# A change to a kernel

A Trainium2 kernel in raw Bass. Each change is traced through the code before it is run; then its result is given, and at the end why.

## The inputs

From the reference program:

~~~python
kernel_name = 'mk_gnn_ffn_d2_gnn_r16_ba2c1b'
~~~

The reference program's inputs, by name, type and shape:

~~~text
x: float32 [3125, 512]
src: int32 [50000]
dst: int32 [50000]
L0_gnn_Ws: float32 [8, 512, 64]
L0_gnn_Wb: float32 [8, 64]
L0_gnn_a_w: float32 [8, 128]
L0_gnn_a_b: float32 [8]
L0_ffn_Wr: float32 [512, 8]
L0_ffn_W1: float32 [8, 512, 128]
L0_ffn_b1: float32 [8, 128]
L0_ffn_W2: float32 [8, 128, 512]
L0_ffn_b2: float32 [8, 512]
L1_gnn_W_l: float32 [512, 512]
L1_gnn_W_r: float32 [512, 512]
L1_gnn_b: float32 [512]
L1_ffn_gate_w: float32 [64, 512]
L1_ffn_w1: float32 [64, 512, 256]
L1_ffn_w3: float32 [64, 512, 256]
L1_ffn_w2: float32 [64, 256, 512]
L1_ffn_sw1: float32 [512, 512]
L1_ffn_sw3: float32 [512, 512]
L1_ffn_sw2: float32 [512, 512]
~~~

## The kernel

This version passes the check below. Parts that the changes do not touch are left out, as marked.

~~~python
from contextlib import ExitStack
import numpy as np
import concourse.bass as bass
from concourse import mybir
ALU = mybir.AluOpType
ACT = mybir.ActivationFunctionType
AX = mybir.AxisListType
F32 = mybir.dt.float32
BF16 = mybir.dt.bfloat16
I32 = mybir.dt.int32
U32 = mybir.dt.uint32
ds = bass.ds
P = 128
N = 3125
D = 512
KT = D // P
NT = -(-N // P)
NP = NT * P
# ... lines 19 to 33 left out
EXW = H0 + 1
EPS = 1e-5
E0, F0, CAP0 = 8, 128, 256
E1, F1, TOP, CAP1 = 64, 256, 2, 1024
ROUTE_SCALE = 2.5
NOV = (N * TOP) // P
NI1 = E1 + NOV
assert NI1 <= P and NET % EC == 0 and ER <= P and NET * P >= E
def pairs(eng, count, body):
    for u in range(2):
        body(u, 0, u)
    with eng.Fori(1, count // 2) as k:
        for u in range(2):
# ... lines 47 to 52 stand in the diff
def last(n):
    return isinstance(n, int) and n == NT - 1
class Chain:
    def __init__(self, eng, sem, base=0):
        self.eng, self.sem, self.base, self.n = eng, sem, base, 0
    def __call__(self, ins):
        self.n += 1
        ins.then_inc(self.sem, 1)
        self.eng.wait_ge(self.sem, self.base + self.n)
class Phase:
    def __init__(self, nc, name):
# ... lines 64 to 69 left out
    def sb(self, name, shape, dt=F32):
        return self.ctx.enter_context(self.nc.sbuf_tensor(f"{self.name}_{name}", shape, dt))
    def ps(self, name, shape, dt=F32):
        return self.ctx.enter_context(self.nc.psum_tensor(f"{self.name}_{name}", shape, dt))
    def sem(self, name):
        s = self.ctx.enter_context(self.nc.semaphore(f"{self.name}_{name}"))
        self.sems.append(s.num)
        return s
    def gather_sem(self, name):
        return self.nc.alloc_semaphore(f"{self.name}_{name}")
# ... lines 80 to 83 left out
                def _(g):
                    for n in sorted(counted):
                        if n - 1 not in counted:
                            end = n
                            while end in counted:
                                end += 1
                            g.sem_clear(range(n, end))
# ... lines 91 to 96 left out
class Norm:
    def __init__(self, p, nc):
        self.nc = nc
        self.st = p.sb("ln_st", [P, 6])
        self.mv = p.sb("ln_mv", [P, 2])
        self.sd = p.sb("ln_sd", [P, 2])
        self.junk = p.sb("ln_junk", [P, 1])
# ... lines 104 to 106 left out
    def vector(self, v, n, x, out, done):
        ch, vv = Chain(v, self.chain, n * 3), self.nc.vector
# ... lines 109 to 111 left out
        vv.tensor_scalar(self.sd[:, 0:1], self.mv[:, 1:2], EPS, None, ALU.add).then_inc(self.var, 1)
        v.wait_ge(self.root, n + 1)
        ch(vv.reciprocal(self.sd[:, 1:2], self.sd[:, 1:2]))
        vv.tensor_scalar(out, x, self.mv[:, 0:1], self.sd[:, 1:2], ALU.subtract, ALU.mult).then_inc(done, 1)
# ... lines 116 to 118 left out
def build(nc, a, out, stop):
    dram = lambda name, shape, dt=F32: nc.dram_tensor(name, shape, dt, kind="Internal").ap()
# ... lines 121 to 124 left out
    xmid = dram("xmid", [NP, D])
    tab1 = dram("tab1", [NP, D + E0])
    sid = dram("sid", [E0, CAP0], I32)
    tab2 = dram("tab2", [NP, D])
    tab3 = dram("tab3", [NP, D])
    xsh = dram("xsh", [NP, D])
    ys = dram("ys", [NI1 * P, D])
    with ExitStack() as top:
        sb = lambda name, shape, dt=F32: top.enter_context(nc.sbuf_tensor(name, shape, dt))
        K = Shared()
        K.ident = sb("ident", [P, P])
        K.iota = sb("iota", [P, P])
        K.ones = sb("ones", [P, P])
        K.part = sb("part", [P, 1])
        K.src = sb("src_of_item", [P, NIT * SUP], I32)
        K.rel = sb("rel_of_item", [P, NIT * SUP])
        K.blk = sb("blk_of_item", [1, NIT], I32)
        K.junk = sb("junk", [P, D])
        K.xsup = sb("xsup", [1, NX], I32)
        phase_project(nc, K, a, tab0, tabs, esrc, edst)
        phase_tables(nc, K, esrc, edst)
        with nc.sbuf_tensor("acc", [P, NT, D + EXW], F32) as acc:
            with nc.sbuf_tensor("ex", [P, NIT * SUP, EXW], F32) as ex:
                phase_scores(nc, K, tab0, tabs, edst, ex)
                phase_aggregate(nc, K, "g0", tab0, ROW, ex, acc)
            with nc.sbuf_tensor("logits0", [P, NT, E0], F32) as lg:
                phase_attend(nc, K, a, acc, xmid, tab1, lg)
                phase_route0(nc, K, lg, tab1, sid)
        phase_experts0(nc, K, a, tab1, sid, xmid)
        if stop == 2:
            return phase_copy(nc, K, xmid, out)
        phase_norm2(nc, K, xmid, tab2)
# ... lines 157 to 163 stand in the diff
        K.ovf = sb("ovf", [1, P], I32)
        K.nov = sb("nov", [1, 1], I32)
        K.pair = sb("pair_slot", [P, NT, TOP], I32)
        K.gate = sb("pair_gate", [P, NT, TOP])
        with nc.sbuf_tensor("scores1", [P, NT, E1], F32) as sc:
            phase_shared(nc, K, a, xmid, tab3, xsh, sc)
            phase_route1(nc, K, sc)
        phase_experts1(nc, K, a, tab3, ys)
        phase_combine(nc, K, xsh, ys, out)
def phase_project(nc, K, a, tab0, tabs, esrc, edst):
    with Phase(nc, "pj") as p:
        w = p.sb("w", [P, KT, D + 2 * H0])
        aw = p.sb("aw", [P, H0, 2 * HD])
        prod = p.sb("prod", [P, D])
# ... lines 178 to 181 left out
        xt = p.sb("xt", [P, 2, D])
        xn = p.sb("xn", [P, 2, D])
# ... lines 184 to 187 left out
        psT = [p.ps(f"psT{u}", [P, D]) for u in range(2)]
# ... lines 189 to 192 left out
        wl = p.sem("wl")
# ... lines 194 to 196 left out
        xl = [p.sem(f"xl{u}") for u in range(2)]
        normed = p.sem("normed")
        turned = p.sem("turned")
# ... lines 200 to 203 left out
        vch = p.sem("vch")
# ... lines 205 to 207 left out
        def _(g):
            nc.gpsimd.memset(K.ident[:], 0.0).then_inc(idz, 1)
# ... lines 210 to 220 left out
        def _(s):
# ... lines 222 to 228 left out
            def load(n, k, u):
                wait(s, normed, n - 1)
                rows = TAIL if last(n) else P
                src = a["x"][n * P:N, :] if last(n) else a["x"][ds(n * P, P), :]
                s.dma_start(xt[0:rows, u, :], src).then_inc(xl[u], 16)
            pairs(s, NT, load)
        @b.scalar
        def _(c):
# ... lines 237 to 249 left out
            def step(n, k, u):
                if not last(n):
                    ln.scalar(c, n + 1)
                c.wait_ge(turned, n + 1)
                nc.scalar.activation(xnT[:, u, :], psT[u][:], ACT.Copy).then_inc(turned_sb, 1)
                if not (isinstance(n, int) and n == 0):
                    store(n - 1, k + u - 1, 1 - u)
# ... lines 257 to 282 left out
        def _(v):
# ... lines 284 to 307 left out
            def step(n, k, u):
                if not last(n):
                    norm(n + 1, k + u, 1 - u)
                evacuate(n, k, u)
            norm(0, 0, 0)
            pairs(v, NT, step)
def phase_tables(nc, K, esrc, edst):
    with Phase(nc, "tb") as p:
# ... lines 316 to 333 left out
        psX = p.ps("psX", [P, D])
        psY = p.ps("psY", [P, D])
# ... lines 336 to 339 left out
        turned = p.sem("turned")
        gat = p.gather_sem("gat")
        xin = p.sem("xin")
        vch = p.sem("vch")
# ... lines 344 to 349 left out
        def _(s):
            s.dma_start(rowi[:, 0], tiles(flat(esrc))).then_inc(ld, 16)
            s.dma_start(rowi[:, 1], tiles(flat(edst)[SUP * P:SUP * P + ESLOT])).then_inc(ld, 16)
            with nc.allow_non_contiguous_dma(reason="one word per super tile"):
                s.dma_start(b0i[:], edst[1:1 + NSUP, 0:1].rearrange("s o -> o s")).then_inc(ld, 16)
        @b.gpsimd
        def _(g):
            nc.gpsimd.iota(xlow[:], [[0, 1]], base=P, channel_multiplier=P,
                           allow_small_or_imprecise_dtypes=True).then_inc(lowr, 1)
            g.wait_ge(xin, 1)
            g.indirect_dma_start(xi[:, 0, :], None, esrc, bass.IndirectOffsetOnAxis(xsti[:, 2:3], 0)).then_inc(gat, 16)
            g.indirect_dma_start(xi[:, 1, :], None, edst, bass.IndirectOffsetOnAxis(xsti[:, 3:4], 0)).then_inc(gat, 16)
            g.wait_ge(gat, 32)
# ... lines 363 to 425 left out
def phase_scores(nc, K, tab0, tabs, edst, ex):
    NI = NIT * SUP
    with Phase(nc, "sc") as p:
# ... lines 429 to 447 left out
        psT = [p.ps(f"psT{u}", [P, D]) for u in range(2)]
# ... lines 449 to 457 left out
        def _(s):
            s.dma_start(tT[:], tab0[:, D + H0:ROW].rearrange("(t p) h -> p t h", p=P)).then_inc(ld, 16)
            for j in range(3):
                s.dma_start(di[:, j], tiles(flat(edst)[SUP * P - 1 + j:SUP * P - 1 + j + ESLOT])).then_inc(ld, 16)
        @b.gpsimd
        def _(g):
            for j in range(NET):
                g.indirect_dma_start(S[:, j, :], None, tabs,
                                     bass.IndirectOffsetOnAxis(K.src[:, j:j + 1], 0)).then_inc(got, 16)
            g.wait_ge(got, 16 * NET)
# ... lines 468 to 553 left out
            def step(n, k, u):
                if not isinstance(n, int) or n < NIT - 1:
                    onehot(n + 1, k, 1 - u)
                tcopy(n, k, u)
# ... lines 558 to 609 left out
GQ = 4
def phase_aggregate(nc, K, name, table, row, ex, acc):
    with Phase(nc, name) as p:
# ... lines 613 to 617 left out
        got = [p.gather_sem(f"got{q}") for q in range(GQ)]
# ... lines 619 to 658 left out
        def _(v):
# ... lines 660 to 683 left out
            def step(n, k, q):
                if not isinstance(n, int) or n < NIT - 1:
                    prep(n + 1, k + (q + 1) // GQ, (q + 1) % GQ)
                add(n, k, q)
# ... lines 688 to 695 left out
        def _(s):
            s.dma_start(out, src[0:N]).then_inc(d, 16)
            s.wait_ge(d, 16)
# ... lines 699 to 702 left out
def phase_attend(nc, K, a, acc, xmid, tab1, lg):
    with Phase(nc, "at") as p:
        wr = p.sb("wr", [P, KT, E0])
        xt = p.sb("xt", [P, 2, D])
        x1 = p.sb("x1", [P, 2, D])
        den = p.sb("den", [P, NT, H0])
        xn = p.sb("xn", [P, 2, D])
        xnT = p.sb("xnT", [P, 2, D])
        psT = [p.ps(f"psT{u}", [P, D]) for u in range(2)]
        psL = [p.ps(f"psL{u}", [P, D]) for u in range(2)]
        ln = Norm(p, nc)
        wl = p.sem("wl"); normed = p.sem("normed"); turned = p.sem("turned"); copied = p.sem("copied")
        prod = p.sem("prod"); read = p.sem("read"); vch = p.sem("vch"); dch = p.sem("dch")
        xl = [p.sem(f"xl{u}") for u in range(2)]
        st = [p.sem(f"st{u}") for u in range(2)]
        b = p.block(K.counted)
        @b.sync
        def _(s):
            s.dma_start(wr[:], a["L0_ffn_Wr"].rearrange("(kt p) e -> p kt e", p=P)).then_inc(wl, 16)
            def load(n, k, u):
                wait(s, normed, n - 1)
                s.dma_start(xt[0:rows_of(n), u, :], tile_rows(a["x"], n)).then_inc(xl[u], 16)
            pairs(s, NT, load)
        @b.scalar
        def _(c):
            def step(n, k, u):
                ln.scalar(c, n)
                c.wait_ge(normed, n + 1)
                c.dma_start(xmid[ds(n * P, P), :], x1[:, u, :]).then_inc(st[u], 16)
                c.dma_start(tab1[ds(n * P, P), 0:D], xn[:, u, :]).then_inc(st[u], 16)
                c.wait_ge(turned, n + 1)
                nc.scalar.activation(xnT[:, u, :], psT[u][:], ACT.Copy).then_inc(copied, 1)
# ... lines 735 to 753 left out
        def _(v):
# ... lines 755 to 769 left out
            def step(n, k, u):
                if not last(n):
                    norm(n + 1, k + u, 1 - u)
                v.wait_ge(prod, n + 1)
                vv.tensor_scalar(lg[:, ds(n, 1), :].rearrange("p o e -> p (o e)"), psL[u][:, 0:E0], 0.0, None,
                                 ALU.add).then_inc(read, 1)
# ... lines 776 to 778 left out
def phase_route0(nc, K, lg, tab1, sid):
# ... lines 780 to 782 left out
    with Phase(nc, "r0") as p:
# ... lines 784 to 809 left out
        ps = [p.ps(f"ps{u}", [P, D]) for u in range(4)]
# ... lines 811 to 815 left out
        def _(g):
            nc.gpsimd.affine_select(out=tri[:], in_=K.ones[:], compare_op=ALU.is_gt, fill=0.0, base=0,
                                    pattern=[[1, P]], channel_multiplier=-1).then_inc(g1, 1)
            nc.gpsimd.iota(tio[:], [[1, NT]], base=0, channel_multiplier=0,
                           allow_small_or_imprecise_dtypes=True).then_inc(g1, 1)
        @b.sync
        def _(s):
            s.wait_ge(dd, 1)
            s.dma_start(tab1[:, D:D + E0].rearrange("(t p) e -> p t e", p=P), v_[:]).then_inc(st, 16)
            s.wait_ge(dd, 2)
            s.dma_start(sid.rearrange("e (a b) -> a e b", b=S), idi[:]).then_inc(st, 16)
            s.wait_ge(st, 32)
        @b.scalar
        def _(c):
            c.wait_ge(ex, 1)
            nc.scalar.activation(v_[:], v_[:], ACT.Exp).then_inc(xe, 1)
        flat = lambda t: t[:].rearrange("p t e -> p (t e)")
        @b.tensor
        def _(t):
# ... lines 835 to 841 left out
            def count(n, k, u):
# ... lines 843 to 861 left out
        def _(v):
# ... lines 863 to 889 left out
            def step(n, k, u):
# ... lines 891 to 937 left out
def phase_experts0(nc, K, a, tab1, sid, xmid):
# ... lines 939 to 941 left out
    with Phase(nc, "e0") as p:
# ... lines 943 to 945 left out
        w2 = p.sb("w2", [F0, E0, D])
        b1 = p.sb("b1", [F0, E0])
        b2 = p.sb("b2", [P, E0, D])
        xT = p.sb("xT", [P, 2, KT, CAP0])
        hT = p.sb("hT", [F0, 2, CAP0])
        y = p.sb("y", [P, 2, HC, D])
        psT = [p.ps(f"psT{u}", [P, D]) for u in range(4)]
        psH = [p.ps(f"psH{u}", [P, D]) for u in range(2)]
        psY = [p.ps(f"psY{u}", [P, D]) for u in range(2)]
        il = p.sem("il"); wl = p.sem("wl"); got = p.gather_sem("got"); turned = p.sem("turned"); cop = p.sem("cop")
        hd = p.sem("hd"); act = p.sem("act"); yd = p.sem("yd"); yb = p.sem("yb"); yr = p.sem("yr"); sca = p.gather_sem("sca")
# ... lines 957 to 984 left out
        def _(t):
# ... lines 986 to 988 left out
            for e in range(E0):
# ... lines 990 to 1003 left out
                for c in range(HC):
                    wait(t, yb, HC * e + c - 1)
                    tens.matmul(psY[c][:], hT[:, u, c * P:(c + 1) * P], w2[:, e, :],
                                start=True, stop=True).then_inc(yd, 1)
        @b.scalar
        def _(c_):
            for e in range(E0):
                u = e % 2
                for c in range(HC):
                    c_.wait_ge(turned, HC * e + c + 1)
                    wait(c_, hd, e - 1)
                    nc.scalar.activation(xT[:, u, :, c * P:(c + 1) * P],
                                         psT[2 * u + c][:].rearrange("p (k t) -> p k t", k=KT), ACT.Copy).then_inc(cop, 1)
                c_.wait_ge(hd, e + 1)
                wait(c_, yd, HC * (e - 1))
                nc.scalar.activation(hT[:, u, :], psH[u][:, 0:CAP0], ACT.Gelu, bias=b1[:, e:e + 1]).then_inc(act, 1)
# ... lines 1020 to 1025 left out
        def _(v):
            for e in range(E0):
                for c in range(HC):
                    v.wait_ge(yd, HC * e + c + 1)
                    wait(v, sca, 16 * HC * (e - 1))
                    nc.vector.tensor_tensor(y[:, e % 2, c, :], psY[c][:], b2[:, e, :], ALU.add).then_inc(yb, 1)
def phase_norm2(nc, K, xmid, tab2):
    with Phase(nc, "n2") as p:
        xt = p.sb("xt", [P, 2, D])
        xn = p.sb("xn", [P, 2, D])
        ln = Norm(p, nc)
        normed = p.sem("normed")
        xl = [p.sem(f"xl{u}") for u in range(2)]
        st = [p.sem(f"st{u}") for u in range(2)]
        b = p.block(K.counted)
        @b.sync
        def _(s):
            def load(n, k, u):
                wait(s, normed, n - 1)
                s.dma_start(xt[:, u, :], xmid[ds(n * P, P), :]).then_inc(xl[u], 16)
            pairs(s, NT, load)
        @b.scalar
        def _(c):
            def step(n, k, u):
                ln.scalar(c, n)
                c.wait_ge(normed, n + 1)
                c.dma_start(tab2[ds(n * P, P), :], xn[:, u, :]).then_inc(st[u], 16)
            pairs(c, NT, step)
            for u in range(2):
                c.wait_ge(st[u], 16 * ((NT + 1 - u) // 2))
        @b.vector
        def _(v):
            def step(n, k, u):
                v.wait_ge(xl[u], k * 16 + 16)
# ... lines 1060 to 1066 stand in the diff
        deg = p.sb("deg", [P, NT, 1])
        xt = p.sb("xt", [P, 2, D])
        xn = p.sb("xn", [P, 2, 2, D])
        xT = p.sb("xT", [P, 2, 2 * KT, P])
# ... lines 1071 to 1076 stand in the diff
        psT = [p.ps(f"psT{u}", [P, D]) for u in range(4)]
# ... lines 1078 to 1084 stand in the diff
        b = p.block(K.counted)
        @b.sync
        def _(s):
            s.dma_start(w[:, 0:KT], a["L1_gnn_W_l"].rearrange("(k p) d -> p k d", p=P)).then_inc(wl, 16)
            s.dma_start(w[:, KT:], a["L1_gnn_W_r"].rearrange("(k p) d -> p k d", p=P)).then_inc(wl, 16)
            s.dma_start(bb[:], a["L1_gnn_b"].partition_broadcast(P)).then_inc(wl, 16)
            def load(n, k, u):
                wait(s, turned, n - 1)
# ... lines 1093 to 1113 stand in the diff
                c.wait_ge(st[u], 16 * ((NT + 1 - u) // 2))
# ... lines 1115 to 1134 stand in the diff
            d = Chain(v, dch)
# ... lines 1136 to 1163 stand in the diff
def phase_shared(nc, K, a, xmid, tab3, xsh, sc):
    with Phase(nc, "sh") as p:
        w13 = p.sb("w13", [P, 2, KT, D])
        w2 = p.sb("w2", [P, KT, D])
        gw = p.sb("gw", [E1, D])
        gT = p.sb("gT", [P, KT, E1])
        xt = p.sb("xt", [P, 3, D])
        xn = p.sb("xn", [P, 2, D])
        xT = p.sb("xT", [P, 2, KT, P])
        sg = p.sb("sg", [P, 2, D])
        hh = p.sb("hh", [P, 2, D])
        hT = p.sb("hT", [P, 2, KT, P])
        z = p.sb("z", [P, 2, D])
        psT = p.ps("psT", [P, D])
        psU = p.ps("psU", [P, D])
# ... lines 1179 to 1181 left out
        psY = p.ps("psY", [P, D])
        wl = p.sem("wl"); nd = p.sem("nd"); turned = p.sem("turned"); cop = p.sem("cop"); ab = p.sem("ab")
        sgd = p.sem("sgd"); hd = p.sem("hd"); ht = p.sem("ht"); hc = p.sem("hc"); yd = p.sem("yd"); zd = p.sem("zd")
        scd = p.sem("scd"); gt = p.sem("gt"); gc = p.sem("gc"); vch = p.sem("vch")
        xl = [p.sem(f"xl{u}") for u in range(2)]
# ... lines 1187 to 1190 left out
        def _(s):
            s.dma_start(gw[:], a["L1_ffn_gate_w"]).then_inc(wl, 16)
            for j, nm in enumerate(("L1_ffn_sw1", "L1_ffn_sw3")):
                s.dma_start(w13[:, j], a[nm].rearrange("(k p) d -> p k d", p=P)).then_inc(wl, 16)
            s.dma_start(w2[:], a["L1_ffn_sw2"].rearrange("(k p) d -> p k d", p=P)).then_inc(wl, 16)
            def load(n, k, u):
                wait(s, zd, n - 1)
                s.dma_start(xt[:, u, :], xmid[ds(n * P, P), :]).then_inc(xl[u], 16)
            pairs(s, NT, load)
        @b.scalar
        def _(c):
            c.wait_ge(gt, 1)
            nc.scalar.activation(gT[:], psG[:, 0:KT * E1].rearrange("p (k e) -> p k e", k=KT), ACT.Copy).then_inc(gc, 1)
            def step(n, k, u):
                c.wait_ge(nd, n + 1)
                c.dma_start(tab3[ds(n * P, P), :], xn[:, u, :]).then_inc(sn[u], 16)
                c.wait_ge(turned, n + 1)
                nc.scalar.activation(xT[:, u], psT[:].rearrange("p (k t) -> p k t", k=KT), ACT.Copy).then_inc(cop, 1)
                c.wait_ge(ab, n + 1)
                wait(c, hd, n - 1)
                nc.scalar.activation(sg[:, u, :], psA[u][:], ACT.Sigmoid)
                nc.scalar.activation(sc[:, ds(n, 1), :].rearrange("p o e -> p (o e)"), psG[:, 0:E1],
                                     ACT.Sigmoid).then_inc(sgd, 1)
                c.wait_ge(ht, n + 1)
                nc.scalar.activation(hT[:, u], psU[:].rearrange("p (k t) -> p k t", k=KT), ACT.Copy).then_inc(hc, 1)
# ... lines 1216 to 1218 left out
            c.wait_ge(sgd, NT)
# ... lines 1220 to 1223 left out
        def _(t):
# ... lines 1225 to 1230 left out
            def up(n, k, u):
# ... lines 1232 to 1253 left out
            def step(n, k, u):
                up(n, k, u)
                down(n, k, u)
            pairs(t, NT, step)
        @b.vector
        def _(v):
            vv = nc.vector
            def norm(n, k, u):
                v.wait_ge(xl[u], k * 16 + 16)
                wait(v, sn[u], k * 16)
                mean = K.mv[:, ds(n, 1), 0:1].rearrange("p o d -> p (o d)")
                rstd = K.mv[:, ds(n, 1), 1:2].rearrange("p o d -> p (o d)")
                vv.tensor_scalar(xn[:, u, :], xt[:, u, :], mean, rstd, ALU.subtract, ALU.mult).then_inc(nd, 1)
            def step(n, k, u):
# ... lines 1268 to 1279 left out
def phase_route1(nc, K, sc):
# ... lines 1281 to 1283 left out
    with Phase(nc, "r1") as p:
# ... lines 1285 to 1291 left out
        within = p.sb("within", [P, NT, E1])
# ... lines 1293 to 1298 left out
        ovi = p.sb("ovi", [P, E1])
        ovx = p.sb("ovx", [P, E1])
# ... lines 1301 to 1306 left out
        item = p.sb("item", [P, NT, TOP])
# ... lines 1308 to 1316 left out
        ps = [p.ps(f"ps{u}", [P, D]) for u in range(4)]
        psI = p.ps("psI", [P, D])
        psT = p.ps("psT", [P, D])
# ... lines 1320 to 1323 left out
        def _(g):
            nc.gpsimd.affine_select(out=tri[:], in_=K.ones[:], compare_op=ALU.is_gt, fill=0.0, base=0,
                                    pattern=[[1, P]], channel_multiplier=-1).then_inc(g1, 1)
            nc.gpsimd.iota(tio[:], [[1, NT], [0, TOP]], base=0, channel_multiplier=0,
                           allow_small_or_imprecise_dtypes=True).then_inc(g1, 1)
        @b.tensor
        def _(t):
# ... lines 1331 to 1353 left out
            tens.transpose(psT[:, 0:NI1], idf[:], K.ident[0:NI1, 0:NI1]).then_inc(vt, 1)
        @b.vector
        def _(v):
# ... lines 1357 to 1381 left out
            for c in range(CH):
                v.wait_ge(vt, 1 + c)
                vv.tensor_copy(within[:, c * TC:(c + 1) * TC, :].rearrange("p t e -> p (t e)"), ps[0][:, 0:TC * E1])
                vv.tensor_copy(tot[:, :, c * TC:(c + 1) * TC],
                               ps[1][:, 0:TC * E1].rearrange("p (t e) -> p e t", e=E1)).then_inc(tv, 1)
            v.wait_ge(tv, CH + 1)
            fl = lambda t: t[:].rearrange("p e t -> p (e t)")
            ch(vv.tensor_tensor_scan(fl(inc), fl(keep), fl(tot), 0.0, ALU.mult, ALU.add))
            ch(vv.tensor_scalar(n_e[:], inc[:, :, NT - 1], float(CAP1), None, ALU.min))
            ch(vv.tensor_tensor(inc[:], inc[:], tot[:], ALU.subtract))
            ch(vv.tensor_tensor(within[:], within[:], inc[:].rearrange("p e t -> p t e"), ALU.add))
            ch(vv.tensor_scalar(n_e[:], n_e[:], -1.0, None, ALU.add))
            ch(vv.tensor_copy(ni[:, 0], n_e[:]))
            ch(vv.tensor_single_scalar(ni[:, 1], ni[:, 0], 7, ALU.arith_shift_right))
# ... lines 1396 to 1403 stand in the diff
            v.wait_ge(vt, CH + 1)
            ch(vv.tensor_copy(K.ovf[:], ps[2][0:1, 0:P]))
            for k in range(TOP):
                ch(vv.tensor_tensor(both[:], oh[:, k], within[:], ALU.mult))
                ch(vv.tensor_reduce(pos[:, :, k], both[:], AX.X, ALU.add))
                ch(vv.tensor_tensor(both[:], oh[:, k], ovx[:].unsqueeze(1).to_broadcast([P, NT, E1]), ALU.mult))
                ch(vv.tensor_reduce(ovb[:, :, k], both[:], AX.X, ALU.add))
            ch(vv.tensor_copy(qi[:, 0], pos[:]))
            ch(vv.tensor_single_scalar(qi[:, 1], qi[:, 0], 7, ALU.arith_shift_right))
            ch(vv.tensor_single_scalar(qi[:, 2], qi[:, 0], P - 1, ALU.bitwise_and))
# ... lines 1414 to 1416 left out
            ch(vv.tensor_scalar(tmp[:], tmp[:], float(E1 - 1), None, ALU.add))
            ch(vv.tensor_tensor(tmp[:], tmp[:], exf[:], ALU.subtract))
            ch(vv.tensor_tensor(tmp[:], tmp[:], far[:], ALU.mult))
            ch(vv.tensor_tensor(item[:], tmp[:], exf[:], ALU.add))
            ch(vv.tensor_scalar(valid[:], pos[:], float(CAP1), None, ALU.is_lt))
            ch(vv.tensor_scalar(tmp[:], item[:], float(P), None, ALU.mult))
            ch(vv.tensor_tensor(tmp[:], tmp[:], qf[:, 1], ALU.add))
            ch(vv.tensor_tensor(tmp[:], tmp[:], valid[:], ALU.mult))
            ch(vv.tensor_scalar(tmp[:], tmp[:], float(NI1 * P - 1), None, ALU.min))
# ... lines 1426 to 1429 left out
            ch(vv.tensor_tensor(item[:], item[:], valid[:], ALU.add))
            fi = item[:].rearrange("p t k -> p (t k)")
            lo = qf[:, 1].rearrange("p t k -> p (t k)")
            ti = tio[:].rearrange("p t k -> p (t k)")
            def pairo(n, k, u):
                wait(v, om, n - 1)
                vv.tensor_scalar(oa[:, u, :], K.iota[:, 0:NI1], fi[:, ds(n, 1)], None, ALU.is_equal)
                vv.tensor_scalar(ob[:, u, 0, :], K.iota[:], lo[:, ds(n, 1)], K.part[:], ALU.is_equal, ALU.mult)
                vv.tensor_scalar(ob[:, u, 1, :], K.iota[:], lo[:, ds(n, 1)], ti[:, ds(n, 1)], ALU.is_equal,
                                 ALU.mult).then_inc(od, 1)
            pairs(v, NT * TOP, pairo)
            v.wait_ge(om, NT * TOP)
            ch(vv.tensor_scalar(idf[:], psI[0:NI1, P:2 * P], float(P), None, ALU.mult))
            vv.tensor_tensor(idf[:], idf[:], psI[0:NI1, 0:P], ALU.add).then_inc(oc, 1)
# ... lines 1444 to 1553 stand in the diff
        g = p.sb("g", [P, 2, TOP, D])
        o = p.sb("o", [P, 2, D])
        zl = [p.sem(f"zl{u}") for u in range(2)]
        got = [p.gather_sem(f"got{u}") for u in range(2)]
        st = [p.sem(f"st{u}") for u in range(2)]
        half = p.sem("half"); od = p.sem("od")
        b = p.block(K.counted)
        @b.sync
        def _(s):
            def load(n, k, u):
                wait(s, od, n - 1)
                s.dma_start(z[:, u, :], xsh[ds(n * P, P), :]).then_inc(zl[u], 16)
            pairs(s, NT, load)
        @b.gpsimd
        def _(q):
            for n in range(NT):
                wait(q, od, n - 1)
                for k in range(TOP):
                    q.indirect_dma_start(g[:, n % 2, k, :], None, ys,
                                         bass.IndirectOffsetOnAxis(K.pair[:, n, k:k + 1], 0)).then_inc(got[n % 2], 16)
        @b.scalar
        def _(c):
            def store(n, k, u):
                c.wait_ge(od, n + 1)
                c.dma_start(tile_rows(out, n), o[0:rows_of(n), u, :]).then_inc(st[u], 16)
            pairs(c, NT, store)
            for u in range(2):
                c.wait_ge(st[u], 16 * ((NT + 1 - u) // 2))
        @b.vector
        def _(v):
            def step(n, k, u):
                v.wait_ge(zl[u], k * 16 + 16)
                v.wait_ge(got[u], k * 32 + 32)
                wait(v, st[u], k * 16)
# ... lines 1588 to 1603 left out
    return run(nc, [arrays], core_ids=[0]).results[0]["out_x"]
~~~

## The check

Each version is built for the chip and then run in the instruction-level simulator with its race detector on. The run must end, and the outputs must be finite and agree with the reference within bounds. A version can fail by a data race, a semaphore race, a deadlock, NaN or inf, wrong values, a read of memory that it has not written, or a refusal by the build. The simulator fills memory that was never written with NaN and refuses most reads of bytes that still belong to an earlier tile.

## Change 1, to the kernel above

~~~diff
--- before.py
+++ after.py
@@ -47,6 +47,24 @@
             body(k * 2 + u, k, u)
     if count % 2:
         body(count - 1, count // 2, 0)
+def skewed(eng, count, skew, body, unroll=2, total=None):
+    first = -(-(skew + 2) // unroll)
+    for n in range(first * unroll):
+        body(n, n // unroll, n % unroll)
+    turns = count // unroll if total is None else total
+    with eng.Fori(first, turns) as k:
+        for u in range(unroll):
+            body(k * unroll + u, k, u)
+    if total is None:
+        for n in range(turns * unroll, count + skew):
+            body(n, n // unroll, n % unroll)
+    else:
+        for u in range(skew):
+            body(total * unroll + u, total, u)
+def back(n, k, u, j):
+    return n - j, k + (u - j) // 2, (u - j) % 2
+def within(n, count):
+    return not isinstance(n, int) or 0 <= n < count
 def wait(eng, sem, value):
     if not isinstance(value, int) or value > 0:
         eng.wait_ge(sem, value)
@@ -157,7 +175,7 @@
         K.mv = sb("ln_mv3", [P, NT, 2])
         with nc.sbuf_tensor("acc1", [P, NT, D + 1], F32) as acc:
             phase_aggregate(nc, K, "g1", tab2, D, None, acc)
-            phase_sage(nc, K, a, acc, tab2, xmid, K.mv)
+            phase_sage(nc, K, a, acc, tab2, xmid, K.mv, ys)
         if stop == 3:
             return phase_copy(nc, K, xmid, out)
         K.slot = sb("slot_of_item", [P, NI1], I32)
@@ -1060,7 +1078,9 @@
                 wait(v, st[u], k * 16)
                 ln.vector(v, n, xt[:, u, :], xn[:, u, :], normed)
             pairs(v, NT, step)
-def phase_sage(nc, K, a, acc, tab2, xmid, mv):
+def phase_sage(nc, K, a, acc, tab2, xmid, mv, ys):
+    ZT = NOV // (NT - 1)
+    assert ZT * (NT - 1) == NOV
     with Phase(nc, "sg") as p:
         w = p.sb("w", [P, 2 * KT, D])
         bb = p.sb("bb", [P, D])
@@ -1071,6 +1091,7 @@
         h = p.sb("h", [P, 2, D])
         sg = p.sb("sg", [P, 2, D])
         x3 = p.sb("x3", [P, 2, D])
+        zeros = p.sb("zeros", [P, ZT, D])
         bst = p.sb("bst", [P, 6])
         junk = p.sb("junk", [P, 1])
         bmv = p.sb("bmv", [P, 2])
@@ -1078,7 +1099,7 @@
         psH = [p.ps(f"psH{u}", [P, D]) for u in range(2)]
         wl = p.sem("wl"); md = p.sem("md"); turned = p.sem("turned"); cop = p.sem("cop"); prod = p.sem("prod")
         hs = p.sem("hs"); sgd = p.sem("sgd"); xd = p.sem("xd"); vch = p.sem("vch"); dch = p.sem("dch"); fin = p.sem("fin")
-        vf = p.sem("vf")
+        vf = p.sem("vf"); zr = p.sem("zr"); zs = p.sem("zs")
         xl = [p.sem(f"xl{u}") for u in range(2)]
         nl = [p.sem(f"nl{u}") for u in range(2)]
         st = [p.sem(f"st{u}") for u in range(2)]
@@ -1093,21 +1114,35 @@
                 s.dma_start(xn[:, u, 1, :], tab2[ds(n * P, P), :]).then_inc(nl[u], 16)
                 wait(s, xd, n - 1)
                 s.dma_start(xt[:, u, :], xmid[ds(n * P, P), :]).then_inc(xl[u], 16)
+                if not last(n):
+                    s.dma_start(ys[ds(n * (ZT * P) + E1 * P, ZT * P), :].rearrange("(j p) d -> p j d", p=P),
+                                zeros[:]).then_inc(zs, 16)
+            s.wait_ge(zr, 1)
             pairs(s, NT, load)
+            s.wait_ge(zs, 16 * (NT - 1))
+        @b.gpsimd
+        def _(g):
+            nc.gpsimd.memset(zeros[:], 0.0).then_inc(zr, 1)
         @b.scalar
         def _(c):
             def step(n, k, u):
-                c.wait_ge(turned, n + 1)
-                for j in range(2):
-                    ins = nc.scalar.activation(xT[:, u, j * KT:(j + 1) * KT, :],
-                                               psT[2 * u + j][:].rearrange("p (k t) -> p k t", k=KT), ACT.Copy)
-                ins.then_inc(cop, 1)
-                c.wait_ge(hs, n + 1)
-                wait(c, xd, n - 1)
-                nc.scalar.activation(sg[:, u, :], h[:, u, :], ACT.Sigmoid).then_inc(sgd, 1)
-                c.wait_ge(xd, n + 1)
-                c.dma_start(xmid[ds(n * P, P), :], x3[:, u, :]).then_inc(st[u], 16)
-            pairs(c, NT, step)
+                if within(n, NT):
+                    c.wait_ge(turned, n + 1)
+                    wait(c, prod, n - 1)
+                    for j in range(2):
+                        ins = nc.scalar.activation(xT[:, u, j * KT:(j + 1) * KT, :],
+                                                   psT[2 * u + j][:].rearrange("p (k t) -> p k t", k=KT), ACT.Copy)
+                    ins.then_inc(cop, 1)
+                m, km, um = back(n, k, u, 1)
+                if within(m, NT):
+                    c.wait_ge(hs, m + 1)
+                    wait(c, xd, m - 1)
+                    nc.scalar.activation(sg[:, um, :], h[:, um, :], ACT.Sigmoid).then_inc(sgd, 1)
+                m, km, um = back(n, k, u, 2)
+                if within(m, NT):
+                    c.wait_ge(xd, m + 1)
+                    c.dma_start(xmid[ds(m * P, P), :], x3[:, um, :]).then_inc(st[um], 16)
+            skewed(c, NT, 2, step)
             c.wait_ge(vf, 1)
             nc.scalar.activation(mv[:, :, 1:2], mv[:, :, 1:2], ACT.Sqrt).then_inc(fin, 1)
             for u in range(2):
@@ -1115,20 +1150,25 @@
         @b.tensor
         def _(t):
             t.wait_ge(wl, 48)
-            def tile(n, k, u):
-                t.wait_ge(md, n + 1)
-                t.wait_ge(nl[u], k * 16 + 16)
-                for j in range(2):
-                    for kt in range(KT):
-                        ins = nc.tensor.transpose(psT[2 * u + j][:, kt * P:(kt + 1) * P],
-                                                  xn[:, u, j, kt * P:(kt + 1) * P], K.ident[:])
-                ins.then_inc(turned, 1)
-                t.wait_ge(cop, n + 1)
-                wait(t, hs, n - 1)
-                for kt in range(2 * KT):
-                    ins = nc.tensor.matmul(psH[u][:], xT[:, u, kt, :], w[:, kt, :], start=(kt == 0), stop=(kt == 2 * KT - 1))
-                ins.then_inc(prod, 1)
-            pairs(t, NT, tile)
+            def step(n, k, u):
+                if within(n, NT):
+                    t.wait_ge(md, n + 1)
+                    t.wait_ge(nl[u], k * 16 + 16)
+                    wait(t, cop, n - 1)
+                    for j in range(2):
+                        for kt in range(KT):
+                            ins = nc.tensor.transpose(psT[2 * u + j][:, kt * P:(kt + 1) * P],
+                                                      xn[:, u, j, kt * P:(kt + 1) * P], K.ident[:])
+                    ins.then_inc(turned, 1)
+                m, km, um = back(n, k, u, 1)
+                if within(m, NT):
+                    t.wait_ge(cop, m + 1)
+                    wait(t, hs, m - 1)
+                    for kt in range(2 * KT):
+                        ins = nc.tensor.matmul(psH[um][:], xT[:, um, kt, :], w[:, kt, :],
+                                               start=(kt == 0), stop=(kt == 2 * KT - 1))
+                    ins.then_inc(prod, 1)
+            skewed(t, NT, 1, step)
         @b.vector
         def _(v):
             vv = nc.vector
@@ -1136,28 +1176,30 @@
             d(vv.tensor_scalar(deg[:], acc[:, :, D:D + 1], 1.0, None, ALU.max))
             d(vv.reciprocal(deg[:], deg[:]))
             v.wait_ge(wl, 48)
-            def mean(n, k, u):
-                wait(v, turned, n - 1)
-                vv.tensor_scalar(xn[:, u, 0, :], acc[:, ds(n, 1), 0:D].rearrange("p o d -> p (o d)"),
-                                 deg[:, ds(n, 1), :].rearrange("p o d -> p (o d)"), None, ALU.mult).then_inc(md, 1)
             def step(n, k, u):
-                if not last(n):
-                    mean(n + 1, k + u, 1 - u)
-                v.wait_ge(prod, n + 1)
-                vv.tensor_tensor(h[:, u, :], psH[u][:], bb[:], ALU.add).then_inc(hs, 1)
-                v.wait_ge(sgd, n + 1)
-                ch = Chain(v, vch, n * 4)
-                ch(vv.tensor_tensor(sg[:, u, :], sg[:, u, :], h[:, u, :], ALU.mult))
-                v.wait_ge(xl[u], k * 16 + 16)
-                wait(v, st[u], k * 16)
-                vv.tensor_tensor(x3[:, u, :], sg[:, u, :], xt[:, u, :], ALU.add).then_inc(xd, 1)
-                v.wait_ge(xd, n + 1)
-                ch(vv.bn_stats(bst[:], x3[:, u, :]))
-                vv.tensor_scalar(junk[:], bst[:, 0:1], 1.0, None, ALU.mult)
-                ch(vv.bn_aggr(bmv[:], bst[:]))
-                ch(vv.tensor_scalar(mv[:, ds(n, 1), :].rearrange("p o d -> p (o d)"), bmv[:], 0.0, None, ALU.add))
-            mean(0, 0, 0)
-            pairs(v, NT, step)
+                if within(n, NT):
+                    wait(v, turned, n - 1)
+                    vv.tensor_scalar(xn[:, u, 0, :], acc[:, ds(n, 1), 0:D].rearrange("p o d -> p (o d)"),
+                                     deg[:, ds(n, 1), :].rearrange("p o d -> p (o d)"), None, ALU.mult).then_inc(md, 1)
+                m, km, um = back(n, k, u, 2)
+                if within(m, NT):
+                    v.wait_ge(prod, m + 1)
+                    wait(v, sgd, m - 1)
+                    vv.tensor_tensor(h[:, um, :], psH[um][:], bb[:], ALU.add).then_inc(hs, 1)
+                m, km, um = back(n, k, u, 3)
+                if within(m, NT):
+                    v.wait_ge(sgd, m + 1)
+                    ch = Chain(v, vch, m * 4)
+                    ch(vv.tensor_tensor(sg[:, um, :], sg[:, um, :], h[:, um, :], ALU.mult))
+                    v.wait_ge(xl[um], km * 16 + 16)
+                    wait(v, st[um], km * 16)
+                    vv.tensor_tensor(x3[:, um, :], sg[:, um, :], xt[:, um, :], ALU.add).then_inc(xd, 1)
+                    v.wait_ge(xd, m + 1)
+                    ch(vv.bn_stats(bst[:], x3[:, um, :]))
+                    vv.tensor_scalar(junk[:], bst[:, 0:1], 1.0, None, ALU.mult)
+                    ch(vv.bn_aggr(bmv[:], bst[:]))
+                    ch(vv.tensor_scalar(mv[:, ds(m, 1), :].rearrange("p o d -> p (o d)"), bmv[:], 0.0, None, ALU.add))
+            skewed(v, NT, 3, step)
             vv.tensor_scalar(mv[:, :, 1:2], mv[:, :, 1:2], EPS, None, ALU.add).then_inc(vf, 1)
             v.wait_ge(fin, 1)
             d(vv.reciprocal(mv[:, :, 1:2], mv[:, :, 1:2]))
@@ -1396,8 +1438,10 @@
             ch(vv.tensor_copy(ovt[:], ni[:, 1]))
             ch(vv.tensor_scalar(ovt[:], ovt[:], 0.0, None, ALU.max))
             ch(vv.tensor_tensor_scan(ovi[:], ovt[:], zero[:], 0.0, ALU.add, ALU.add))
+            ch(vv.tensor_scalar(ovx[0:1, 0:1], ovi[0:1, E1 - 1:E1], float(E1 - 1), None, ALU.add))
+            ch(vv.tensor_copy(K.nov[:], ovx[0:1, 0:1]))
+            ch(vv.tensor_single_scalar(K.nov[:], K.nov[:], 2, ALU.arith_shift_right))
             ch(vv.tensor_tensor(ovx[:], ovi[:], ovt[:], ALU.subtract))
-            ch(vv.tensor_copy(K.nov[:], ovi[0:1, E1 - 1:E1]))
             ch(vv.tensor_scalar(zero[:], ovi[:], K.part[:], None, ALU.is_le))
             ch(vv.tensor_reduce(oq[:], zero[:], AX.X, ALU.add))
             vv.tensor_scalar(oq[:], oq[:], float(E1 - 1), None, ALU.min).then_inc(tv, 1)
@@ -1444,110 +1488,174 @@
             v.wait_ge(vt, CH + 2)
             ch(vv.tensor_copy(K.slot[:], psT[:, 0:NI1]))
 def phase_experts1(nc, K, a, tab3, ys):
+    NW = 4
+    FT = F1 // P
     with Phase(nc, "e1") as p:
-        NG, NW = 4, 2
-        g = p.sb("g", [P, NG, D])
+        g = p.sb("g", [P, NW, D])
         w13 = p.sb("w13", [P, NW, KT, 2 * F1])
-        w2 = p.sb("w2", [P, NW, F1 // P, D])
+        w2 = p.sb("w2", [P, NW, FT, D])
         xT = p.sb("xT", [P, 2, KT, P])
         sg = p.sb("sg", [P, 2, F1])
         hh = p.sb("hh", [P, 2, F1])
-        hT = p.sb("hT", [P, 2, F1 // P, P])
-        y = p.sb("y", [P, 2, D])
-        psX = p.ps("psX", [P, D])
+        hT = p.sb("hT", [P, 2, FT, P])
+        y = p.sb("y", [P, NW, D])
+        fin = p.sb("fin", [1, 1])
+        psX = [p.ps(f"psX{u}", [P, D]) for u in range(2)]
         psH = [p.ps(f"psH{u}", [P, D]) for u in range(2)]
-        psU = p.ps("psU", [P, D])
+        psU = [p.ps(f"psU{u}", [P, D]) for u in range(2)]
         psY = [p.ps(f"psY{u}", [P, D]) for u in range(2)]
-        got = [p.gather_sem(f"got{q}") for q in range(NG)]
+        got = [p.gather_sem(f"got{q}") for q in range(NW)]
         wl = [p.sem(f"wl{q}") for q in range(NW)]
-        st = [p.sem(f"st{u}") for u in range(2)]
-        turned = p.sem("turned"); cop = p.sem("cop"); up = p.sem("up"); sgd = p.sem("sgd"); hd = p.sem("hd")
-        ht = p.sem("ht"); hc = p.sem("hc"); yd = p.sem("yd"); yc = p.sem("yc"); vch = p.sem("vch")
+        vl = [p.sem(f"vl{q}") for q in range(NW)]
+        st = [p.sem(f"st{q}") for q in range(NW)]
+        turned = p.sem("turned")
+        cop = p.sem("cop")
+        up = p.sem("up")
+        sgd = p.sem("sgd")
+        hd = p.sem("hd")
+        ht = p.sem("ht")
+        hc = p.sem("hc")
+        yd = p.sem("yd")
+        yc = p.sem("yc")
+        vch = p.sem("vch")
         b = p.block(K.counted)
-        def load(s, n, u, e):
-            wait(s, yd, n - 1)
+        def turns(eng):
+            return eng.value_load(K.nov[0:1, 0:1], min_val=E1 // NW - 1, max_val=NI1 // NW - 1)
+        def prev(n, k, q, j):
+            return n - j, k + (q - j) // NW, (q - j) % NW
+        def n_ok(n, q, j):
+            if ended[0]:
+                return q < j
+            return not isinstance(n, int) or n >= j
+        ended = [False]
+        def run(eng, skew, step):
+            nt = turns(eng)
+            first = 2
+            for n in range(first * NW):
+                step(n, n // NW, n % NW)
+            with eng.Fori(first, nt + 1) as k:
+                for q in range(NW):
+                    step(k * NW + q, k, q)
+            ended[0] = True
+            for q in range(skew):
+                step(nt * NW + (NW + q), nt + 1, q)
+            ended[0] = False
+            return nt
+        def load(s, n, k, q, e):
+            wait(s, up, n - NW + 1)
             for j, nm in enumerate(("L1_ffn_w1", "L1_ffn_w3")):
-                s.dma_start(w13[:, u, :, j * F1:(j + 1) * F1],
-                            a[nm][ds(e, 1)].rearrange("o (k p) f -> p (o k) f", p=P)).then_inc(wl[u], 16)
-            s.dma_start(w2[:, u], a["L1_ffn_w2"][ds(e, 1)].rearrange("o (k p) d -> p (o k) d", p=P)).then_inc(wl[u], 16)
+                s.dma_start(w13[:, q, :, j * F1:(j + 1) * F1],
+                            a[nm][ds(e, 1)].rearrange("o (k p) f -> p (o k) f", p=P)).then_inc(wl[q], 16)
+            wait(s, yd, n - NW + 1)
+            s.dma_start(w2[:, q], a["L1_ffn_w2"][ds(e, 1)].rearrange("o (k p) d -> p (o k) d", p=P)).then_inc(vl[q], 16)
         @b.sync
         def _(s):
-            pairs(s, E1, lambda n, k, u: load(s, n, u, n))
-            with s.Fori(E1 // 2, NI1 // 2) as k:
-                for u in range(2):
-                    e = s.value_load(K.ovf[0:1, ds(k * 2 + (u - E1), 1)], min_val=0, max_val=E1 - 1)
-                    load(s, k * 2 + u, u, e)
+            for q in range(NW):
+                load(s, q, 0, q, q)
+            with s.Fori(1, E1 // NW) as k:
+                for q in range(NW):
+                    load(s, k * NW + q, k, q, k * NW + q)
+            with s.Fori(E1 // NW, turns(s) + 1) as k:
+                for q in range(NW):
+                    e = s.value_load(K.ovf[0:1, ds(k * NW + (q - E1), 1)], min_val=0, max_val=E1 - 1)
+                    load(s, k * NW + q, k, q, e)
         @b.gpsimd
-        def _(q):
-            for n in range(NI1):
-                wait(q, turned, n - NG + 1)
-                q.indirect_dma_start(g[:, n % NG, :], None, tab3,
-                                     bass.IndirectOffsetOnAxis(K.slot[:, n:n + 1], 0)).then_inc(got[n % NG], 16)
-        def quads(body):
-            def run(eng):
-                for q in range(4):
-                    body(eng, q, 0, q)
-                with eng.Fori(1, NI1 // 4) as k:
-                    for q in range(4):
-                        body(eng, k * 4 + q, k, q)
-            return run
+        def _(g_):
+            def gather(n):
+                wait(g_, turned, n - NW + 1)
+                g_.indirect_dma_start(g[:, n % NW, :], None, tab3,
+                                      bass.IndirectOffsetOnAxis(K.slot[:, n:n + 1], 0)).then_inc(got[n % NW], 16)
+            for n in range(E1):
+                gather(n)
+            nt = turns(g_)
+            for k in range(E1 // NW, NI1 // NW):
+                with g_.If(nt > k - 1):
+                    for q in range(NW):
+                        gather(k * NW + q)
         @b.tensor
         def _(t):
             tens = nc.tensor
-            def item(t, n, k, q):
+            def step(n, k, q):
                 u = q % 2
-                t.wait_ge(got[q], k * 16 + 16)
-                for kt in range(KT):
-                    ins = tens.transpose(psX[:, kt * P:(kt + 1) * P], g[:, q, kt * P:(kt + 1) * P], K.ident[:])
-                ins.then_inc(turned, 1)
-                t.wait_ge(cop, n + 1)
-                t.wait_ge(wl[u], k * 96 + (48 if q < 2 else 96))
-                wait(t, hd, n - 1)
-                for kt in range(KT):
-                    ins = tens.matmul(psH[u][:], xT[:, u, kt, :], w13[:, u, kt, :], start=(kt == 0), stop=(kt == KT - 1))
-                ins.then_inc(up, 1)
-                t.wait_ge(hd, n + 1)
-                for c in range(F1 // P):
-                    ins = tens.transpose(psU[:, c * P:(c + 1) * P], hh[:, u, c * P:(c + 1) * P], K.ident[:])
-                ins.then_inc(ht, 1)
-                t.wait_ge(hc, n + 1)
-                wait(t, yc, n - 1)
-                for c in range(F1 // P):
-                    ins = tens.matmul(psY[u][:], hT[:, u, c, :], w2[:, u, c, :], start=(c == 0), stop=(c == F1 // P - 1))
-                ins.then_inc(yd, 1)
-            quads(item)(t)
+                m, km, qm = prev(n, k, q, 1)
+                if n_ok(n, q, 1):
+                    um = qm % 2
+                    t.wait_ge(cop, m + 1)
+                    t.wait_ge(wl[qm], km * 32 + 32)
+                    wait(t, hd, m - 1)
+                    for kt in range(KT):
+                        ins = tens.matmul(psH[um][:], xT[:, um, kt, :], w13[:, qm, kt, :],
+                                          start=(kt == 0), stop=(kt == KT - 1))
+                    ins.then_inc(up, 1)
+                m, km, qm = prev(n, k, q, 2)
+                um = qm % 2
+                if n_ok(n, q, 2):
+                    t.wait_ge(hd, m + 1)
+                    wait(t, hc, m - 1)
+                    for c in range(FT):
+                        ins = tens.transpose(psU[um][:, c * P:(c + 1) * P], hh[:, um, c * P:(c + 1) * P], K.ident[:])
+                    ins.then_inc(ht, 1)
+                if n_ok(n, q, 0):
+                    t.wait_ge(got[q], k * 16 + 16)
+                    wait(t, cop, n - 1)
+                    for kt in range(KT):
+                        ins = tens.transpose(psX[u][:, kt * P:(kt + 1) * P], g[:, q, kt * P:(kt + 1) * P], K.ident[:])
+                    ins.then_inc(turned, 1)
+                if n_ok(n, q, 2):
+                    t.wait_ge(hc, m + 1)
+                    t.wait_ge(vl[qm], km * 16 + 16)
+                    wait(t, yc, m - 1)
+                    for c in range(FT):
+                        ins = tens.matmul(psY[um][:], hT[:, um, c, :], w2[:, qm, c, :], start=(c == 0), stop=(c == FT - 1))
+                    ins.then_inc(yd, 1)
+            run(t, 2, step)
         @b.scalar
         def _(c):
-            def item(c, n, k, q):
-                u = q % 2
-                c.wait_ge(turned, n + 1)
-                nc.scalar.activation(xT[:, u], psX[:].rearrange("p (k t) -> p k t", k=KT), ACT.Copy).then_inc(cop, 1)
-                c.wait_ge(up, n + 1)
-                nc.scalar.activation(sg[:, u, :], psH[u][:, 0:F1], ACT.Sigmoid).then_inc(sgd, 1)
-                c.wait_ge(ht, n + 1)
-                nc.scalar.activation(hT[:, u], psU[:, 0:F1].rearrange("p (c t) -> p c t", t=P), ACT.Copy).then_inc(hc, 1)
-                c.wait_ge(yd, n + 1)
-                if isinstance(n, int):
-                    wait(c, st[u], 16 * (n // 2))
-                else:
-                    c.wait_ge(st[u], k * 32 + 16 * (q // 2))
-                nc.scalar.activation(y[:, u, :], psY[u][:], ACT.Copy).then_inc(yc, 1)
-                c.wait_ge(yc, n + 1)
-                c.dma_start(ys[ds(n * P, P), :], y[:, u, :]).then_inc(st[u], 16)
-            quads(item)(c)
-            for u in range(2):
-                c.wait_ge(st[u], 16 * (NI1 // 2))
+            def step(n, k, q):
+                m, km, qm = prev(n, k, q, 1)
+                um = qm % 2
+                if n_ok(n, q, 1):
+                    c.wait_ge(up, m + 1)
+                    nc.scalar.activation(sg[:, um, :], psH[um][:, 0:F1], ACT.Sigmoid).then_inc(sgd, 1)
+                m, km, qm = prev(n, k, q, 2)
+                um = qm % 2
+                if n_ok(n, q, 2):
+                    c.wait_ge(ht, m + 1)
+                    wait(c, yd, m - 1)
+                    nc.scalar.activation(hT[:, um], psU[um][:, 0:F1].rearrange("p (c t) -> p c t", t=P),
+                                         ACT.Copy).then_inc(hc, 1)
+                if n_ok(n, q, 0):
+                    u = q % 2
+                    c.wait_ge(turned, n + 1)
+                    wait(c, up, n - 1)
+                    nc.scalar.activation(xT[:, u], psX[u][:].rearrange("p (k t) -> p k t", k=KT), ACT.Copy).then_inc(cop, 1)
+                m, km, qm = prev(n, k, q, 3)
+                if n_ok(n, q, 3):
+                    c.wait_ge(yc, m + 1)
+                    c.dma_start(ys[ds(m * P, P), :], y[:, qm, :]).then_inc(st[qm], 16)
+            nt = run(c, 3, step)
+            for q in range(NW):
+                c.wait_ge(st[q], nt * 16 + 16)
+            nc.scalar.activation(fin[:], K.part[0:1, :], ACT.Copy)
         @b.vector
         def _(v):
             vv = nc.vector
-            def item(v, n, k, q):
-                u = q % 2
-                v.wait_ge(sgd, n + 1)
-                ch = Chain(v, vch, n)
-                ch(vv.tensor_tensor(sg[:, u, :], sg[:, u, :], psH[u][:, 0:F1], ALU.mult))
-                wait(v, ht, n - 1)
-                vv.tensor_tensor(hh[:, u, :], sg[:, u, :], psH[u][:, F1:2 * F1], ALU.mult).then_inc(hd, 1)
-            quads(item)(v)
+            def step(n, k, q):
+                m, km, qm = prev(n, k, q, 1)
+                um = qm % 2
+                if n_ok(n, q, 1):
+                    v.wait_ge(sgd, m + 1)
+                    ch = Chain(v, vch, m)
+                    ch(vv.tensor_tensor(sg[:, um, :], sg[:, um, :], psH[um][:, 0:F1], ALU.mult))
+                    wait(v, ht, m - 1)
+                    vv.tensor_tensor(hh[:, um, :], sg[:, um, :], psH[um][:, F1:2 * F1], ALU.mult).then_inc(hd, 1)
+                m, km, qm = prev(n, k, q, 2)
+                um = qm % 2
+                if n_ok(n, q, 2):
+                    v.wait_ge(yd, m + 1)
+                    wait(v, st[qm], km * 16)
+                    vv.tensor_copy(y[:, qm, :], psY[um][:]).then_inc(yc, 1)
+            run(v, 2, step)
 def phase_combine(nc, K, xsh, ys, out):
     with Phase(nc, "cb") as p:
         z = p.sb("z", [P, 2, D])
~~~

### Trace

1. The diff, in order.
- New helpers `skewed`, `back` and a module-level `within`.
- `phase_sage` gains `ys`, a `zeros` tile [P,2,512] and semaphores `zr`, `zs`; sync stores zeros and gpsimd does a memset.
- Sage scalar, tensor and vector bodies become staged: `xT`, `psT`, `psH`, `h`, `sg`, `x3`, with `cop`, `prod`, `hs`, `sgd`, `xd`, `st`.
- `phase_route1`: `K.nov` is computed through `ovx` and a shift by 2.
- `phase_experts1`: four slots for `g`, `w13`, `w2`, `y`; paired `psX`, `psU`; new `vl`; `fin`; runtime trip count from `K.nov`; `If` around gathers.

2. `skewed` ranges, NT = 25. Scalar skew 2: first = 2, static n 0..3, Fori(2,12) gives 4..23, tail 24..26. Tensor skew 1: first = 2, same body, tail 24, 25. Vector skew 3: first = 3, static 0..5, Fori(3,12) gives 6..23, tail 24..27. `back(2k,k,0,3)` gives m = 2k-3, km = k-2, um = 1, and (2k-3)//2 = k-2. In the tail n = 27, k = 13, u = 1 gives m = 24, km = 12, um = 0. Every tile runs each stage once. In `phase_route1` the name `within` is a local tensor, so the module function is untouched there.

3. The zero stores. NOV = 6250//128 = 48 and ZT = 2, so the assert holds. Tile n writes rows 8192+256n to 8192+256n+255; n = 23 ends at 14336 = NI1*P. `not last(n)` drops only n = 24, so 24 DMAs and `s.wait_ge(zs, 16 * (NT - 1))` is the full total. Many of these DMAs share `zs`; the Trainium skill's DMA page warns that intermediate counts are ambiguous, but only the full total is awaited. `zr` orders the memset before the first read. The source and destination views are both [P,2,D].

4. Sage hazards by slot.
- `xT[u]` is rewritten after `wait(c, prod, n - 1)`: the matmuls of n-2 are done.
- `psT` is rewritten after `wait(t, cop, n - 1)`: the copy of n-2 is done.
- `psH[um]` after `wait(t, hs, m - 1)`: the read of m-2 is done.
- `h[um]` after `wait(v, sgd, m - 1)`: sigmoid of m-2 is done, and vector's own read of m-2 was chained one step earlier. Example m = 10 at step 12; tile 8's multiply was at step 11.
- `sg[um]` after `wait(c, xd, m - 1)`.
- Vector reads its own `h` only after `sgd >= m+1`, which scalar gives after `hs >= m+1`, so completion is carried round.
- `x3[um]` after `st[um] >= km*16`: m = 24 needs 192 = 12 stores of even tiles 0..22. Correct.
- `bst` and `bmv` stay under `Chain(v, vch, m * 4)`, four counted calls per tile.

5. Can sage stall? Take n = 10. Transposes of 10 need md = 11 (vector step 10, first stage) and `nl` from load 10, which comes after load 9 waited for `xd >= 8`, meaning tile 7's x3, produced in vector step 10. That step needs prod 9 (matmul of tile 8, tensor step 9), sgd 7 and 8 (scalar steps 7 and 8). Scalar step 8 ends on xd 7 (tile 6, vector step 9), all earlier. Scalar step 9 waits hs 9 (vector step 10) and xd 8 (vector step 10), neither of which needs scalar step 9: vector step 10 requires cop 9 through matmul 8, given in scalar step 8. No cycle. At the head, tile 0's h waits in vector step 2 for matmul 0 in tensor step 1, which needs md 2 and cop 1. Available.

6. `K.nov`. With T overflow blocks it becomes (T+63)>>2: T = 0 gives 15, T = 48 gives 27, matching `min_val=E1 // NW - 1` and `max_val=NI1 // NW - 1`. The four quads-per-trip cover 4(nt+1) >= 64+T items. `ovx[0:1,0:1]` is written and read inside `ch`, then overwritten after the chained copy; `ovi` already exists. The shift on I32 has the form already used on `ni`. Values are below 2^24. Is row 0 enough? The former code took the same row of `ovi`. Closed.

7. Drain of the expert pipeline. `run`: static 0..7, Fori(2, nt+1), then steps 4(nt+1)+q. With `ended`, `q < j`: j = 1 runs q = 0 with m = 4nt+3, km = nt, qm = 3; j = 2 runs q = 0, 1; j = 3 runs q = 0..2 for scalar's skew of 3. Each stage gets all 4(nt+1) items. Vector and tensor use at most j = 2 and skew 2. Since nt >= 15 the main loop always has trips. Only sync's `s.Fori(E1 // NW, turns(s) + 1)` can be empty, at T = 0; how the builder treats that is unseen, as is a register bound in general.

8. Expert hazards.
- `g[n%4]`: `wait(g_, turned, n - NW + 1)` covers item n-4; `If(nt > k - 1)` is nt >= k, the same set of items as the other engines.
- `w13[q]` waits `up >= n-3`, `w2[q]` waits `yd >= n-3`. Both cover item n-4.
- `wl[qm]` gets 2 DMAs per item: `km * 32 + 32`; `vl` gets one: `km * 16 + 16`. A next increment on the slot is gated by the consuming matmul, so no other increment can meet the wait.
- `xT[u]` by `up >= n-1`; `psX[u]` by `cop >= n-1`; `psU` by `hc >= m-1`; `hT` by `yd >= m-1`; `psY` by `yc >= m-1`; `hh` by `ht >= m-1`.
- `sg[um]` has no direct wait in scalar. Does sigmoid of m overtake vector's reads for m-2? It waits `up >= m+1`, and that matmul waited `hd >= m-1`, signalled by the `hh` write of m-2, the last read of that `sg` and `psH`. Closed.
- `y[qm]` waits `st[qm] >= km*16`, exactly the stores of earlier items in the slot; the final wait is nt*16+16 = 16(nt+1).

9. Expert progress, step 10. Tensor: up 9 needs cop 10 (scalar step 9), hd 8 (vector step 8). Transposes of hh 8 need hd 9 (vector step 9, first stage: sgd 9 from scalar step 9, up 9 from tensor step 9). Y matmul of 8 needs hc 9, in scalar step 10 second stage, after up 10 and ht 9, both already issued earlier in tensor step 10. Scalar's xT copy of 10 needs turned 11, also before the Y matmul. Scalar step 9 ends on yc 7, from vector step 8. Vector step 10's y copy needs yd 9, the same step's Y matmul; nothing in tensor step 10 needs it. No cycle. Drain steps have the same order with fewer stages.

10. Banks and bytes. PSUM in `e1`: 2+2+2+2 = 8 banks of 2 KiB, the whole of PSUM and no more. SBUF: 32768+16384+8192+8192 for slots plus about 10 KiB, near 74 KiB, far below 208. Sage adds 4096 B to about 103 KiB of its own.

11. `fin` copy: one scalar instruction on [1,1], reading `K.part`, with no increment. Its address lies past about 74 KiB of phase tiles, while `phase_combine` uses about 16 KiB, so no later tile of that phase overlaps it.

12. Rows of `ys` past the run items: zeros from step 3 fill 8192..14335, and items 0..63 are always run. Rows read by combine are therefore written. Zero stores end inside sage before the expert stores; the internals of `Phase` at block end are left out.

13. Weighing. No slot, count or cycle fails. The riskiest access is the sigmoid write of `sg[um]`, closed by `wait(t, hd, m - 1)` before the matmul; the remaining doubt is the register loop bound and `value_load` on every engine. The forecast is that the version passes.

Verdict before the run: it passes the check (chance of passing: 77 in 100).

### Result

The version passed the check.

## Why change 1 passed

A near version produced NaN or inf:

~~~text
NonfiniteError: ys has 38400 nan elements, 58.59375% of the runs that the gather moves
~~~

From that version to this one:

~~~diff
--- before.py
+++ after.py
@@ -176,5 +176,5 @@
         with nc.sbuf_tensor("acc1", [P, NT, D + 1], F32) as acc:
             phase_aggregate(nc, K, "g1", tab2, D, None, acc)
-            phase_sage(nc, K, a, acc, tab2, xmid, K.mv)
+            phase_sage(nc, K, a, acc, tab2, xmid, K.mv, ys)
         if stop == 3:
             return phase_copy(nc, K, xmid, out)
@@ -1079,5 +1079,7 @@
                 ln.vector(v, n, xt[:, u, :], xn[:, u, :], normed)
             pairs(v, NT, step)
-def phase_sage(nc, K, a, acc, tab2, xmid, mv):
+def phase_sage(nc, K, a, acc, tab2, xmid, mv, ys):
+    ZT = NOV // (NT - 1)
+    assert ZT * (NT - 1) == NOV
     with Phase(nc, "sg") as p:
         w = p.sb("w", [P, 2 * KT, D])
@@ -1090,4 +1092,5 @@
         sg = p.sb("sg", [P, 2, D])
         x3 = p.sb("x3", [P, 2, D])
+        zeros = p.sb("zeros", [P, ZT, D])
         bst = p.sb("bst", [P, 6])
         junk = p.sb("junk", [P, 1])
@@ -1097,5 +1100,5 @@
         wl = p.sem("wl"); md = p.sem("md"); turned = p.sem("turned"); cop = p.sem("cop"); prod = p.sem("prod")
         hs = p.sem("hs"); sgd = p.sem("sgd"); xd = p.sem("xd"); vch = p.sem("vch"); dch = p.sem("dch"); fin = p.sem("fin")
-        vf = p.sem("vf")
+        vf = p.sem("vf"); zr = p.sem("zr"); zs = p.sem("zs")
         xl = [p.sem(f"xl{u}") for u in range(2)]
         nl = [p.sem(f"nl{u}") for u in range(2)]
@@ -1112,5 +1115,13 @@
                 wait(s, xd, n - 1)
                 s.dma_start(xt[:, u, :], xmid[ds(n * P, P), :]).then_inc(xl[u], 16)
+                if not last(n):
+                    s.dma_start(ys[ds(n * (ZT * P) + E1 * P, ZT * P), :].rearrange("(j p) d -> p j d", p=P),
+                                zeros[:]).then_inc(zs, 16)
+            s.wait_ge(zr, 1)
             pairs(s, NT, load)
+            s.wait_ge(zs, 16 * (NT - 1))
+        @b.gpsimd
+        def _(g):
+            nc.gpsimd.memset(zeros[:], 0.0).then_inc(zr, 1)
         @b.scalar
         def _(c):
~~~

The easiest place to break is an output row that the expert phase no longer computes. After the change it runs only `4*(nt+1)` items, not all NI1 = 112. Rows of the skipped items in `ys` then have no expert store. The line that keeps them defined is the sage store to `ys[ds(n * (ZT * P) + E1 * P, ZT * P), :]` from `zeros`. Its 24 stores of 256 rows cover 8192 to 14335, and `s.wait_ge(zs, 16 * (NT - 1))` awaits the full total of 384. Items 0 to 63 always run and write the rows below 8192.

The near version lacks exactly these lines and reports 38400 NaN elements. That is 75 rows of 512, out of the 128 rows of one gather (58.59375%). The last token tile has 3125 - 3072 = 53 real rows and 75 padding rows, so the padding rows' `K.pair` entries likely point at a skipped item, perhaps at the clamp `float(NI1 * P - 1)`; the index lines for this are partly left out. The rule comes from the check: DRAM never written reads as NaN, and the gather moves padding rows too.

On a chip. No chip run of this version is shown, and a pass in the simulator leaves that open.

The trace in hindsight. The forecast was right. Steps 3 and 12 decided it: zeros cover 8192 to 14335 and items 0 to 63 always run. The trace did not identify the padding rows as the likely readers.

Step 9 is false at "up 9 needs cop 10": at tensor step 10 the matmul is item 9 and gives up 10; the conclusion stands. Step 10 is false at "about 103 KiB of its own": sage's own tiles total about 50 KiB before `zeros`, and about 100 KiB only with `acc1`.

Step 11 guessed at allocator placement, and step 12 noted that `Phase` is left out. The pass settles for the checker the register loop bound and `value_load` on every engine; whether a run took the empty sync loop of T = 0 is not shown.

To carry over. When a fixed trip count becomes a runtime one, list the rows that skipped trips used to write, and check that every row a later gather can address, padding rows of the last tile included, is still written.
